# A change to a kernel

A Trainium2 kernel in raw Bass. Each change is traced through the code before it is run; then its result is given, and at the end why.

## The inputs

From the reference program:

~~~python
kernel_name = 'mk_vit_tower_cls_d4_tok_img768_r4_6d49c2'
~~~

The reference program's inputs, by name, type and shape:

~~~text
x: float32 [32, 3, 64, 64]
cls_tok: float32 [1, 1, 192]
L0_tok_W: float32 [192, 768]
L0_tok_b: float32 [192]
L0_attn_wq: float32 [192, 192]
L0_attn_bq: float32 [192]
L0_attn_wk: float32 [192, 192]
L0_attn_bk: float32 [192]
L0_attn_wv: float32 [192, 192]
L0_attn_bv: float32 [192]
L0_attn_wo: float32 [192, 192]
L0_attn_bo: float32 [192]
L0_ffn_gate_w: float32 [192, 16]
L0_ffn_gate_b: float32 [16]
L0_ffn_bias: float32 [16]
L0_ffn_Wu: float32 [16, 192, 128]
L0_ffn_bu: float32 [16, 128]
L0_ffn_Wg: float32 [16, 192, 128]
L0_ffn_bg: float32 [16, 128]
L0_ffn_Wd: float32 [16, 128, 192]
L0_ffn_bd: float32 [16, 192]
L0_ffn_sWu: float32 [192, 128]
L0_ffn_sbu: float32 [128]
L0_ffn_sWg: float32 [192, 128]
L0_ffn_sbg: float32 [128]
L0_ffn_sWd: float32 [128, 192]
L0_ffn_sbd: float32 [192]
L1_attn_w: float32 [1, 576]
L1_ffn_gate_weight: float32 [8, 192]
L1_ffn_gate_bias: float32 [8]
L1_ffn_w1: float32 [8, 128, 192]
L1_ffn_w2: float32 [8, 192, 128]
L1_ffn_w3: float32 [8, 128, 192]
L1_ffn_sw1: float32 [128, 192]
L1_ffn_sw2: float32 [192, 128]
L1_ffn_sw3: float32 [128, 192]
L2_attn_w_qkv: float32 [576, 192]
L2_attn_b_qkv: float32 [576]
L2_attn_w_proj: float32 [192, 192]
L2_attn_b_proj: float32 [192]
L2_ffn_norm_scale: float32 [192]
L2_ffn_gate_w: float32 [16, 192]
L2_ffn_gate_b: float32 [16]
L2_ffn_mlp1_w: float32 [16, 768, 192]
L2_ffn_mlp1_b: float32 [16, 768]
L2_ffn_mlp2_w: float32 [16, 192, 384]
L2_ffn_mlp2_b: float32 [16, 192]
L3_attn_dw_w: float32 [192, 1, 9]
L3_attn_pw_w: float32 [12, 16, 16]
L3_attn_pw_b: float32 [192]
L3_attn_ak_w: float32 [12, 9, 16]
L3_attn_ak_b: float32 [108]
L3_attn_pt_w: float32 [192, 192]
L3_attn_pt_b: float32 [192]
L3_ffn_W1: float32 [8, 768, 192]
L3_ffn_b1: float32 [8, 768]
L3_ffn_W2: float32 [8, 192, 768]
L3_ffn_b2: float32 [8, 192]
L3_ffn_Wr1: float32 [192, 192]
L3_ffn_br1: float32 [192]
L3_ffn_Wr2: float32 [8, 192]
L3_ffn_br2: float32 [8]
~~~

## The kernel

This version passes the check below. Parts that the changes do not touch are left out, as marked.

~~~python
from contextlib import ExitStack
import numpy as np
import concourse.bass as bass
from concourse import mybir
F32 = mybir.dt.float32
F32R = mybir.dt.float32r
BF16 = mybir.dt.bfloat16
I32 = mybir.dt.int32
ALU = mybir.AluOpType
ACT = mybir.ActivationFunctionType
AX = mybir.AxisListType.X
IMAGES, PATCHES = 32, 16
SEQ = PATCHES + 1
TOKENS = IMAGES * SEQ
D = 192
KC = 96
CH = D // KC
PER_TILE = 7
TR = PER_TILE * SEQ
TILES = -(-IMAGES // PER_TILE)
TPAD = TILES * TR
LAST = TOKENS - (TILES - 1) * TR
HALF = TOKENS // 2
FIRST = -(-HALF // TR)
HEADS, HD = 12, 16
HPC = HEADS // CH
# ... lines 27 to 32 stand in the diff
BIG = 2.0 ** 60
GMAX = 17
NEVER, MARK = -3.0e38, 3.0e38
MOE = [
    dict(kind="silu", n=17, pairs=1, routed=16, top=4, groups=8, top_groups=4, shared=1, bias=True),
    dict(kind="silu", n=9, pairs=1, routed=8, top=2, groups=4, top_groups=2, shared=1, bias=False),
    dict(kind="swiglu", n=16, pairs=3, routed=16, top=4, groups=0, top_groups=0, shared=0, bias=True),
    dict(kind="relu", n=8, pairs=3, routed=8, top=2, groups=0, top_groups=0, shared=0, bias=True),
]
for _m in MOE:
# ... lines 43 to 45 left out
    _m["loops"] = (_m["n"] - 1) // 2
MAXP, MAXB = 3, 6
PACKS = {
    "p_tok": [("ind", 128, TPAD), ("tokb", 128, D), ("ident", 128, 128)],
# ... lines 50 to 56 stand in the diff
             ("ptw", 97, CH * D), ("shift", TR, TAPS * TR), ("wr1", KC, CH * D), ("br1", KC, CH),
             ("gw3", 97, CH * 8), ("b2_3", 8, D)],
}
def vit_tower(nc, A, out):
    with ExitStack() as ctx:
        def sb(name, shape, dt=F32):
            return ctx.enter_context(nc.sbuf_tensor(name, shape, dt))
        def sem(name):
            return ctx.enter_context(nc.semaphore(name))
        V = {}
        packs = {}
        for p, items in PACKS.items():
            packs[p] = sb(p, [128, sum(c for _, _, c in items)])
            at = 0
            for name, rows, cols in items:
                V[name] = packs[p][:, at:at + cols]
                at += cols
        def v3(name, a):
            return V[name].rearrange("p (a b) -> p a b", a=a)
        maskA = sb("maskA", [128, TR], BF16)
        maskB = sb("maskB", [128, 4 * TR], BF16)
        h = sb("h", [128, TILES, D])
        xhat = sb("xhat", [128, TILES, D])
        xrms = sb("xrms", [128, TILES, D])
# ... lines 81 to 88 stand in the diff
        hidden_or_scores = sb("hidden_or_scores", [128, 2 * MAXB * TOKENS])
        patches = hidden_or_scores[:, 0:IN_CH * (D + TPAD)].rearrange("p (c r) -> p c r", c=IN_CH)
        n = 2 * HEADS * TR
        kmask = hidden_or_scores[:, 0:n].rearrange("p (b h r) -> p b h r", b=2, h=HEADS)
        prob = hidden_or_scores[:, n:2 * n].rearrange("p (b h r) -> p b h r", b=2, h=HEADS)
        probT = sb("probT", [128, 2, HEADS, TR])
        prod = hidden_or_scores[:, 0:2 * TAPS * D].rearrange("p (b k d) -> p b k d", b=2, k=TAPS)
        vpad_all = sb("vpad", [128, 2 * HEADS * KC + KC])
        vpad = vpad_all[:, 0:2 * HEADS * KC].rearrange("p (b h c) -> p b h c", b=2, h=HEADS)
        smax = sb("smax", [128, HEADS])
        nbias = sb("nbias", [128, 2, HEADS])
# ... lines 100 to 106 stand in the diff
        xpad = sb("xpad", [128, CH, TILES * PER_TILE, LPAD])
        dwc = uT
        fold = sb("fold", [128, TAPS, KC])
        ca = sb("ca", [128, CH, TPAD])
# ... lines 111 to 131 left out
        pick = sb("pick", [128, TILES, 16])
        gpick = sb("gpick", [128, TILES, 8])
        chosen = sb("chosen", [128, TILES, 24])
        largest = sb("largest", [128, TILES, 8])
# ... lines 136 to 143 stand in the diff
        masks_in = sem("masks_in")
        vec = sem("vec_step")
        filled = sem("filled")
        tok_psum = sem("tok_psum")
        ln_ready = sem("ln_ready")
        xT_psum = sem("xT_psum")
        xT_ready = sem("xT_ready")
# ... lines 151 to 158 left out
        s_psum = sem("s_psum")
        smax_ready = sem("smax_ready")
# ... lines 161 to 199 left out
        bias_psum = sem("bias_psum")
# ... lines 201 to 214 left out
        y_psum = sem("y_psum")
        y_added = sem("y_added")
        h_done = sem("h_done")
        stored = sem("stored")
        for L, m in enumerate(MOE):
            prev = MOE[:L]
            m["u0"] = sum(p["n"] * p["units"] for p in prev)
            m["y0"] = sum(p["n"] * 3 for p in prev)
            m["q0"] = sum(p["n"] * p["pairs"] for p in prev)
            m["s0"] = sum(p["n"] * p["units"] for p in prev if p["kind"] == "swiglu")
            for b in range(2):
                m[f"w{b}"] = sum((p["n"] + b) // 2 for p in prev)
                m[f"b{b}"] = sum((p["n"] + b) // 2 for p in prev if p["bias"])
        def x_bank(n, t):
            return (7, 2, 6, 7, 6)[t] if n in (2, 4, 6) else 6 + t % 2
        def weigh(eng, t, part):
            k0, k1 = ((0, TAPS_A), (TAPS_A, TAPS))[part]
            shape = [TR, k1 - k0, HEADS, HD]
            eng.tensor_tensor(prod[0:TR, t % 2, k0:k1, :].rearrange("p k (h d) -> p k h d", d=HD),
                              vtok[0:TR, t, :].rearrange("p (h d) -> p h d", d=HD).unsqueeze(1).broadcast_to(shape),
                              moved[0:TR, k0:k1, t, :].unsqueeze(3).broadcast_to(shape),
                              ALU.mult).then_inc(prod_ready[part], 1)
        def image_half(f):
            mid = TILES * PER_TILE // 2 * SEQ
            return (0, mid) if f == 0 else (mid, TPAD)
        def rows(t):
            return TR if t < TILES - 1 else LAST
        def need(eng, s, n):
            if n > 0:
                eng.wait_ge(s, n)
        block = ctx.enter_context(nc.Block())
        @block.sync
        def _(sp):
# ... lines 248 to 259 left out
            def load_rest(L, e, b):
# ... lines 261 to 271 left out
                else:
                    sp.wait_ge(y_psum, (e - 1) * 3 + m["y0"])
# ... lines 274 to 299 left out
            for t in range(TILES):
                sp.wait_ge(h_done, t + 1)
                sp.dma_start(out[t * TR:t * TR + rows(t), :], h[0:rows(t), t, :]).then_inc(stored, 16)
            sp.wait_ge(stored, 16 * TILES)
        @block.tensor
        def _(pe):
            def bank(i, r=TR, c0=0, c1=512):
                return ps[0:r, i, c0:c1]
# ... lines 308 to 319 left out
            def transpose_x(n, t0, t1):
                for t in range(t0, t1):
                    pe.wait_ge(ln_ready, TILES * n + t + 1)
                    before = [p for p in range(t) if x_bank(n, p) == x_bank(n, t)]
                    if before:
                        pe.wait_ge(xT_ready, TILES * n + before[-1] + 1)
# ... lines 326 to 331 left out
            def attention(a, n):
# ... lines 333 to 335 left out
                def project_qk(t):
                    pe.wait_ge(xT_ready, TILES * n + t + 1)
# ... lines 338 to 350 left out
                def transpose_qk(t):
                    pe.wait_ge(rope_ready, g0 + t + 1)
                    need(pe, h_added, h0 + max(t - 2, 0))
                    need(pe, qkT_ready, g0 + t)
                    for c in range(2 * CH):
                        last = pe.transpose(ps[0:KC, 2, c * TR:(c + 1) * TR],
                                            qk[0:TR, t % 2, c * KC:(c + 1) * KC], V["ident"][0:TR, 0:TR])
                    last.then_inc(qkT_psum, 1)
                def scores(t):
# ... lines 360 to 363 left out
                    for g in range(3):
                        need(pe, exp_ready, 3 * (g0 + t - 1) + g + 1)
                        for c in range(CH):
                            a0, a1 = max(4 * g, HPC * c), min(4 * g + 4, HPC * c + HPC)
                            if a0 < a1:
                                o = bank(3 + g, TR, (a0 - 4 * g) * TR, (a1 - 4 * g) * TR)
# ... lines 370 to 376 stand in the diff
                        if g == 1:
                            pe.wait_ge(xT_ready, TILES * (n + 1) + max(t - 1, 0))
                        if g == 0:
                            pe.wait_ge(xT_ready, TILES * (n + 1))
                        if g == 2:
                            pe.wait_ge(pT0_ready, g0 + t + 1)
                        else:
                            need(pe, pT_ready, 2 * (g0 + t))
                        for i in range(4):
                            last = pe.transpose(ps[0:TR, 6 + g % 2, i * TR:(i + 1) * TR],
                                                prob[0:TR, t % 2, 4 * g + i, :], V["ident"][0:TR, 0:TR])
# ... lines 388 to 396 left out
                def output_projection(t):
                    pe.wait_ge(o_ready, g0 + t + 1)
                    pe.wait_ge(qkT_ready, g0 + min(t + 3, TILES))
                    need(pe, h_added, h0 + t)
                    for c in range(CH):
                        k = KC + c
                        last = pe.matmul(bank(2, TR, 0, D), oT[0:k, c, :], wo[0:k, c, :],
                                         start=(c == 0), stop=(c == 1))
                    last.then_inc(proj_psum, 1)
                def transpose_result(t):
                    pe.wait_ge(ln_ready, TILES * (n + 1) + t + 1)
                    pe.wait_ge(xT_ready, TILES * (n + 1) + t)
                    pe.wait_ge(pT_ready, 2 * (g0 + min(t + 2, TILES)))
                    transpose_tile(n + 1, t, 7)
                transpose_x(n, 0, 2)
                project_qk(0)
                transpose_x(n, 2, TILES)
                pe.wait_ge(xT_ready, TILES * n + 2)
                transpose_qk(0)
                project_qk(1)
                for s in range(TILES + 3):
                    if s < TILES:
                        scores(s)
                    if s >= 3:
                        transpose_result(s - 3)
# ... lines 422 to 430 left out
                        transpose_qk(s + 1)
                    if 0 <= s - 1 < TILES:
                        outputs(s - 1)
            def trilinear(n):
                def scores(t):
                    pe.wait_ge(xT_ready, TILES * n + t + 1)
                    need(pe, tri_exp, t - 1)
                    o = bank(3 + t % 2, TR, 0, TR)
                    pe.matmul(o, maskA[:, :], maskB[:, 0:TR], start=True, stop=False)
                    for c in range(CH):
# ... lines 441 to 447 stand in the diff
                    pe.wait_ge(tri_exp, t + 1)
                    need(pe, triT_ready, t - 1)
                    pe.transpose(ps[0:TR, (5, 2)[t % 2], 0:TR], prob[0:TR, t % 2, 0, :],
                                 V["ident"][0:TR, 0:TR]).then_inc(triT_psum, 1)
                def outputs(t):
                    pe.wait_ge(triT_ready, t + 1)
                    need(pe, h_added, TILES + t - 1)
                    pe.matmul(bank(t % 2, TR, 0, D), probT[0:TR, t % 2, 0, :], xhat[0:TR, t, :],
                              start=True, stop=True).then_inc(trio_psum, 1)
                transpose_x(n, 0, 2)
                pe.wait_ge(packed["p_l1"], 16)
# ... lines 459 to 469 left out
            def convolution(n):
# ... lines 471 to 475 left out
                for f in range(2):
                    a0, a1 = image_half(f)
# ... lines 478 to 483 left out
                for f in range(2):
                    a0, a1 = image_half(f)
                    pe.matmul(bank(f, KC, 0, a1 - a0), v3("pww", CH)[0:KC, 0, :], dwc[0:KC, 0, a0:a1],
                              start=True, stop=True).then_inc(pw_psum, 1)
                def values(t):
                    pe.wait_ge(xT_ready, TILES * (n + 1))
# ... lines 490 to 527 left out
            def mixture(L, n):
# ... lines 529 to 532 left out
                def gate_logits():
                    src = xT
                    pe.wait_ge(xT_ready, TILES * (n + 1))
                    if L == 3:
                        wr1 = v3("wr1", CH)
                        for q in range(CH):
                            for f in range(2):
                                w = TPAD // 2 + f
                                a0 = f * (TPAD // 2)
# ... lines 542 to 546 left out
                        src = rT
# ... lines 548 to 575 left out
                def down(e, b, loads):
# ... lines 577 to 582 left out
                    for k in range(3):
                        if not (isinstance(e, int) and e == 0):
                            pe.wait_ge(y_added, (e - 1) * 3 + (m["y0"] + k + 1))
# ... lines 586 to 591 left out
                        last.then_inc(y_psum, 1)
# ... lines 593 to 605 left out
                if m["bias"]:
                    G = m["n"]
                    at = sum(1 for x in MOE[:L] if x["bias"])
                    pe.wait_ge(cw_ready, L + 1)
                    for t in range(4):
                        last = pe.transpose(bank(7, G, t * TR, (t + 1) * TR), cw[0:TR, t, 0:G], V["ident"][0:TR, 0:TR])
                    last.then_inc(cwT_psum, 1)
                    pe.wait_ge(cwT_ready, 2 * at + 1)
                    pe.transpose(bank(7, G, 0, TR), cw[0:TR, 4, 0:G], V["ident"][0:TR, 0:TR]).then_inc(cwT_psum, 1)
                    pe.wait_ge(cwT_ready, 2 * at + 2)
                    pe.wait_ge(a_used, m["u0"] + m["n"] * U)
                    pe.wait_ge(b_used, m["u0"] + m["n"] * U)
                    for t in range(TILES):
                        last = pe.matmul(bank(t // 2, rows(t), (t % 2) * D, (t % 2 + 1) * D),
                                         cwT[0:G, t * TR:t * TR + rows(t)], V[f"b2_{L}"][0:G, :], start=True, stop=True)
                    last.then_inc(bias_psum, 1)
                e = m["n"] - 1
# ... lines 623 to 629 stand in the diff
            transpose_x(3, 0, FIRST)
            mixture(1, 3)
            pe.wait_ge(packed["p_l2"], 16)
            attention(1, 4)
# ... lines 634 to 639 left out
        def _(sc_):
            act_ = sc_.activation
            def take_tile(n, t, b):
                sc_.wait_ge(xT_psum, TILES * n + t + 1)
                src = ps[0:KC, b, 0:CH * TR].rearrange("p (c r) -> p c r", c=CH)
                r = rows(t)
                a0 = t * TR
                if n == 5:
                    for c in range(CH):
                        scale = V["nscale"][0:KC, c:c + 1]
                        act_(xh[0:KC, c, a0:a0 + r], src[:, c, 0:r], ACT.Copy, scale=scale)
                        last = act_(xT[0:KC, c, a0:a0 + TR], src[:, c, :], ACT.Copy, scale=scale)
                else:
                    if n % 2:
                        act_(xh[0:KC, :, a0:a0 + r], src[:, :, 0:r], ACT.Copy)
                    if n == 2:
# ... lines 656 to 662 stand in the diff
                                 src[:, c, :].rearrange("p (i s) -> p i s", i=PER_TILE), ACT.Copy).then_inc(pad_ready, 1)
                    last = act_(xT[0:KC, :, a0:a0 + TR], src, ACT.Copy)
                last.then_inc(xT_ready, 1)
# ... lines 666 to 676 stand in the diff
                    sc_.wait_ge(v_psum, g0 + t + 1)
                    need(sc_, o_psum, g0 + t - 1)
                    for c in range(CH):
                        w = HPC * (KC + HD)
                        v0 = ((t % 2) * HEADS + c * HPC) * KC
                        last = act_(vpad_all[0:TR, v0:v0 + w].rearrange("p (h d) -> p h d", h=HPC)[:, :, 0:HD],
# ... lines 683 to 689 stand in the diff
                        last = act_(prob[0:TR, t % 2, hh, :], ps[0:TR, 3 + g, i * TR:(i + 1) * TR], ACT.Exp,
                                    bias=nbias[0:TR, t % 2, hh:hh + 1], scale=HD ** -0.5,
                                    accum_out=rowsum[0:TR, t % 2, hh:hh + 1])
                    last.then_inc(exp_ready, 1)
                def take_p(t):
                    need(sc_, o_psum, g0 + t - 1)
                    sc_.wait_ge(pT_psum, 3 * (g0 + t) + 1)
                    act_(probT[0:TR, t % 2, 0:4, :], ps[0:TR, 6, 0:4 * TR].rearrange("p (c r) -> p c r", c=4),
                         ACT.Copy).then_inc(pT0_ready, 1)
# ... lines 699 to 717 left out
                    if s < TILES:
                        exps(s, 2)
            def trilinear():
                for s in range(TILES + 1):
                    if s < TILES:
                        sc_.wait_ge(tri_max, s + 1)
                        need(sc_, triT_psum, s - 1)
                        act_(prob[0:TR, s % 2, 0, :], ps[0:TR, 3 + s % 2, 0:TR], ACT.Exp,
                             bias=nmax[0:TR, s:s + 1], accum_out=psumr[0:TR, s:s + 1]).then_inc(tri_exp, 1)
                    if s >= 1:
                        t = s - 1
                        sc_.wait_ge(triT_psum, t + 1)
                        need(sc_, trio_psum, t - 1)
                        act_(probT[0:TR, t % 2, 0, :], ps[0:TR, (5, 2)[t % 2], 0:TR], ACT.Copy).then_inc(triT_ready, 1)
            def convolution():
                for t in range(TILES):
                    sc_.wait_ge(vt_psum, t + 1)
                    act_(vtok[0:TR, t, :], ps[0:TR, 6 + t % 2, 0:D], ACT.Copy).then_inc(vt_ready, 1)
                sc_.wait_ge(kern_sub, 1)
                act_(kexp[0:TR, :, :], kexp[0:TR, :, :], ACT.Exp).then_inc(kern_exp, 1)
                for b, (k0, k1) in enumerate(((0, TAPS_A), (TAPS_A, TAPS))):
                    sc_.wait_ge(moved_psum, b + 1)
                    n = (k1 - k0) * TILES * HEADS
                    act_(moved[0:TR, k0:k1, :, :].rearrange("p k t h -> p (k t h)"), ps[0:TR, b, 0:n],
                         ACT.Copy).then_inc(moved_ready, 1)
            def split(L, e, b, j, loads):
                m = MOE[L]
                cols = slice(j * 256, (j + 1) * 256)
                sc_.wait_ge(w1_loaded[b], loads * 16)
                if isinstance(e, int) and e < 2:
                    need(sc_, hid_psum, m["u0"])
                else:
                    sc_.wait_ge(hid_psum, (e - 2) * m["units"] + (m["u0"] + 2 * j + 2))
                act_(W1h[0:KC, b, :, cols], W1[0:KC, b, :, cols], ACT.Copy).then_inc(w1_high, 1)
# ... lines 752 to 755 left out
            def mixture(L):
                m = MOE[L]
                P, U, E = m["pairs"], m["units"], m["routed"]
                if L == 3:
                    for q in range(CH):
                        for f in range(2):
                            w = TPAD // 2 + f
                            a0 = f * (TPAD // 2)
                            sc_.wait_ge(r_psum, 2 * q + f + 1)
                            act_(rT[0:KC, q, a0:a0 + w], ps[0:KC, 2 + 2 * q + f, 0:w], ACT.Relu,
                                 bias=V["br1"][0:KC, q:q + 1]).then_inc(r_ready, 1)
                sc_.wait_ge(gate_in, L + 1)
                act_(sc[0:TR, :, 0:E], sc[0:TR, :, 0:E] if L != 1 else lg[0:TR, :, 0:E],
                     ACT.Sigmoid if L == 1 else ACT.Exp).then_inc(gate_out, 1)
                def units(e, b, loads, ahead=True):
                    if m["bias"] and m["kind"] != "swiglu":
                        sc_.wait_ge(biases_loaded[b], (loads + m[f"b{b}"]) * 16)
                    for u in range(U):
                        j, f = u // 2, u % 2
                        U0 = m["u0"] + u
                        if m["kind"] == "silu":
                            sc_.wait_ge(hid_psum, e * U + (U0 + 1))
                            if not (isinstance(e, int) and U0 + e * U < 2):
                                sc_.wait_ge(b_used, e * U + (U0 - 1))
                            bias = biases[:, b, 2 * j:2 * j + 1] if m["bias"] else 0.0
                            act_(gate[:, f, :], ps[:, 2 * f, 0:HALF], ACT.Silu, bias=bias).then_inc(a_used, 1)
                        elif m["kind"] == "relu":
                            sc_.wait_ge(hid_psum, e * U + (U0 + 1))
                            act_(act[:, b, 2 * j, f * HALF:(f + 1) * HALF], ps[:, 2 * f, 0:HALF], ACT.Relu,
                                 bias=biases[:, b, 2 * j:2 * j + 1]).then_inc(a_used, 1)
                        else:
                            sc_.wait_ge(a_used, e * U + (U0 + 1))
                            if not (isinstance(e, int) and u + e * U < 2):
                                sc_.wait_ge(glu_ready, e * U + (u - 1))
                            act_(gsig[:, f, :], gate[:, f, :], ACT.Sigmoid, scale=1.702).then_inc(sig_ready, 1)
# ... lines 791 to 801 left out
                if m["bias"]:
                    G = m["n"]
                    at = sum(1 for x in MOE[:L] if x["bias"])
                    sc_.wait_ge(cwT_psum, 2 * at + 1)
                    act_(cwT[0:G, 0:4 * TR], ps[0:G, 7, 0:4 * TR], ACT.Copy).then_inc(cwT_ready, 1)
                    sc_.wait_ge(cwT_psum, 2 * at + 2)
                    act_(cwT[0:G, 4 * TR:5 * TR], ps[0:G, 7, 0:TR], ACT.Copy).then_inc(cwT_ready, 1)
            take_x(0)
# ... lines 810 to 823 stand in the diff
            take_x(7)
            mixture(3)
        @block.gpsimd
        def _(pool):
            pool.memset(vpad_all[:, :], 0.0).then_inc(filled, 1)
            pool.memset(xpad[:, :, :, :], 0.0).then_inc(filled, 1)
            def attention(a):
                g0 = TILES * a
                def mask_keys(t):
                    pool.wait_ge(qkT_ready, g0 + t + 1)
                    pool.tensor_tensor(kmask[0:KC, t % 2, HPC:, :],
                                       qkT[0:KC, t % 2, CH + 1, :].unsqueeze(1).broadcast_to([KC, HPC, TR]),
                                       V["hmask"][0:KC, :].unsqueeze(2).broadcast_to([KC, HPC, TR]),
                                       ALU.mult).then_inc(kmask_ready[1], 1)
                def normalise(t):
                    pool.wait_ge(rowsum_ready, g0 + t + 1)
                    p = prob[0:TR, t % 2, :, :]
                    pool.tensor_tensor(p, p, rowsum[0:TR, t % 2, :].unsqueeze(2).broadcast_to([TR, HEADS, TR]),
                                       ALU.mult).then_inc(prob_ready, 1)
# ... lines 843 to 854 left out
            def split(L, e, b, j):
# ... lines 856 to 858 left out
                pool.tensor_tensor(W1l[0:KC, b, :, cols], W1[0:KC, b, :, cols],
                                   W1h[0:KC, b, :, cols].bitcast(F32), ALU.subtract).then_inc(w1_low, 1)
# ... lines 861 to 864 left out
            def mixture(L):
                m = MOE[L]
                P, U = m["pairs"], m["units"]
                def units(e, b, ahead=True):
                    for u in range(U):
                        j, f = u // 2, u % 2
                        if m["kind"] == "swiglu":
                            pool.wait_ge(sig_ready, e * U + (u + 1))
                            pool.tensor_tensor(gsig[:, f, :], gate[:, f, :], gsig[:, f, :],
                                               ALU.mult).then_inc(glu_ready, 1)
# ... lines 875 to 886 left out
            pool.tensor_copy(maskA[:, :], V["same_q"]).then_inc(masks_in, 1)
            pool.tensor_copy(maskB[:, :], V["same_k"]).then_inc(masks_in, 1)
# ... lines 889 to 897 left out
            pool.tensor_tensor(fold[0:KC, :, :], v3("pww", CH)[0:KC, 1, :].unsqueeze(1).broadcast_to([KC, TAPS, KC]),
                               v3("dww", CH)[0:KC, 1, :].unsqueeze(2).broadcast_to([KC, TAPS, KC]),
                               ALU.mult).then_inc(folded, 1)
# ... lines 901 to 904 left out
        def _(dve):
            steps = [0]
            def link(ins):
                steps[0] += 1
                ins.then_inc(vec, 1)
                dve.wait_ge(vec, steps[0])
            tt, ts, stt = dve.tensor_tensor, dve.tensor_scalar, dve.scalar_tensor_tensor
            def rsqrt(dst, x, t0, t1):
                y, a = nt[0:TR, 0, t0:t1], nt[0:TR, 1, t0:t1]
                link(ts(nti[0:TR, t0:t1], x.bitcast(I32), 1, None, ALU.logical_shift_right))
                link(ts(y.bitcast(I32), nti[0:TR, t0:t1], -1.0, float(0x5F3759DF + 2 ** 30 - 2 ** 22), ALU.mult, ALU.add))
                for k in range(3):
                    if t1 - t0 == 1:
                        link(stt(out=a, in0=y, scalar=x, in1=y, op0=ALU.mult, op1=ALU.mult))
                    else:
                        link(tt(a, y, y, ALU.mult))
                        link(tt(a, a, x, ALU.mult))
                    link(stt(out=dst if k == 2 else y, in0=a, scalar=1.5, in1=y, op0=ALU.add, op1=ALU.mult))
            def statistics(t0, t1):
                for t in range(t0, t1):
                    last = dve.bn_stats(st[0:TR, t, :], h[0:TR, t, :])
                link(last)
                for t in range(t0, t1):
                    dve.bn_aggr(mv[0:TR, t, :], st[0:TR, t, :]).then_inc(vec, 1)
                    steps[0] += 1
            def low_tokens(L, t0, t1):
                for t in range(t0, t1):
                    dve.wait_ge(xT_ready, TILES * (2 * L + 1) + t + 1)
                    a0, a1 = t * TR, t * TR + rows(t)
                    tt(xl[0:KC, :, a0:a1], xT[0:KC, :, a0:a1], xh[0:KC, :, a0:a1].bitcast(F32),
                       ALU.subtract).then_inc(x_low, 1)
# ... lines 936 to 962 stand in the diff
                sin = V[f"sin{a}"][0:TR, :]
                def rotate(t):
                    src = ps[0:TR, 0, 0:2 * D].rearrange("p (g d) -> p g d", d=HD)
                    r0 = rope[0:TR, 0, :].rearrange("p (g d) -> p g d", d=HD)
                    r1 = rope[0:TR, 1, :].rearrange("p (g d) -> p g d", d=HD)
                    dve.wait_ge(qk_psum, g0 + t + 1)
                    tt(r0, src, cos, ALU.mult)
                    for f in range(2):
                        w = HD // 2
                        last = tt(r1[:, :, f * w:(f + 1) * w], src[:, :, (1 - f) * w:(2 - f) * w],
                                  sin[:, f * w:(f + 1) * w].unsqueeze(1).broadcast_to([TR, 2 * HEADS, w]), ALU.mult)
                    last.then_inc(rope_used, 1)
                    dve.wait_ge(rope_used, g0 + t + 1)
                    need(dve, qkT_psum, g0 + t - 1)
                    tt(qk[0:TR, t % 2, :], rope[0:TR, 0, :], rope[0:TR, 1, :], ALU.add).then_inc(rope_ready, 1)
                    dve.wait_ge(rope_ready, g0 + t + 1)
                def mask_keys(t):
                    dve.wait_ge(qkT_ready, g0 + t + 1)
                    tt(kmask[0:KC, t % 2, 0:HPC, :],
# ... lines 982 to 991 stand in the diff
                def take_p(t):
                    need(dve, o_psum, g0 + t - 1)
                    for g in (1, 2):
                        dve.wait_ge(pT_psum, 3 * (g0 + t) + g + 1)
                        dve.tensor_copy(probT[0:TR, t % 2, 4 * g:4 * g + 4, :],
                                        ps[0:TR, 6 + g % 2, 0:4 * TR].rearrange("p (c r) -> p c r", c=4)).then_inc(pT_ready, 1)
                def take_o(t):
                    dve.wait_ge(o_psum, g0 + t + 1)
                    need(dve, proj_psum, g0 + t)
                    dve.tensor_copy(oT[0:KC, :, :],
                                    ps[0:KC, 1, 0:CH * TR].rearrange("p (c r) -> p c r", c=CH)).then_inc(o_ready, 1)
                def add(t):
                    dve.wait_ge(proj_psum, g0 + t + 1)
                    tt(h[0:TR, t, :], ps[0:TR, 2, 0:D], h[0:TR, t, :], ALU.add).then_inc(h_added, 1)
# ... lines 1006 to 1030 left out
            def trilinear():
                def add(t):
                    dve.wait_ge(trio_psum, t + 1)
                    link(dve.reciprocal(rsum[0:TR, t:t + 1], psumr[0:TR, t:t + 1]))
                    stt(out=h[0:TR, t, :], in0=ps[0:TR, t % 2, 0:D], scalar=rsum[0:TR, t:t + 1],
                        in1=h[0:TR, t, :], op0=ALU.mult, op1=ALU.add).then_inc(h_added, 1)
                    dve.wait_ge(h_added, TILES + t + 1)
                for s in range(TILES + 2):
                    if s < TILES:
                        dve.wait_ge(tri_psum, s + 1)
                        dve.tensor_reduce(nmax[0:TR, s:s + 1], ps[0:TR, 3 + s % 2, 0:TR], AX, ALU.max,
                                          negate=True).then_inc(tri_max, 1)
                    if s >= 2:
                        add(s - 2)
                        statistics(s - 2, s - 1)
                    if s - 2 == FIRST - 1:
                        layernorm(3, 0, FIRST)
                low_tokens(1, 0, FIRST)
                layernorm(3, FIRST, TILES)
                low_tokens(1, FIRST, TILES)
            def convolution():
                dve.wait_ge(pad_ready, CH * TILES)
                dst = dwc[0:KC, 0, :].rearrange("p (i s) -> p i s", s=SEQ)
                w = v3("dww", CH)[0:KC, 0, :]
                link(ts(dst, xpad[0:KC, 0, :, 0:SEQ], w[:, 0:1], None, ALU.mult))
                for k in range(1, TAPS):
                    ins = stt(out=dst, in0=xpad[0:KC, 0, :, k:k + SEQ], scalar=w[:, k:k + 1], in1=dst,
                              op0=ALU.mult, op1=ALU.add)
                    if k < TAPS - 1:
                        link(ins)
                ins.then_inc(dw_ready, 1)
                dve.wait_ge(xT_ready, 7 * TILES)
                for i, (c, f) in enumerate(((1, 0), (1, 1), (0, 0), (0, 1))):
                    a0, a1 = image_half(f)
                    dve.wait_ge(pw_psum, i + 1)
                    stt(out=ca[0:KC, c, a0:a1], in0=ps[0:KC, 2 * c + f, 0:a1 - a0], scalar=V["pwb"][0:KC, c:c + 1],
                        in1=xT[0:KC, c, a0:a1], op0=ALU.add, op1=ALU.mult).then_inc(ca_ready, 1)
# ... lines 1068 to 1085 left out
                def add(t):
                    dve.wait_ge(shift_psum, t + 1)
                    tt(conv[0:TR, :].rearrange("p (h d) -> p h d", d=HD),
                       ps[0:TR, 2 + t % 2, 0:D].rearrange("p (h d) -> p h d", d=HD),
                       rtap[0:TR, t, :].unsqueeze(2).broadcast_to([TR, HEADS, HD]), ALU.mult).then_inc(conv_used, 1)
# ... lines 1091 to 1123 left out
            def gating(L, meanwhile):
                m = MOE[L]
                E = m["routed"]
# ... lines 1127 to 1130 left out
                ins = dve.tensor_copy(l, ps[0:TR, 7, 0:16 * TILES].rearrange("p (t e) -> p t e", e=16)[:, :, 0:E])
                if L == 1:
                    ins.then_inc(gate_in, 1)
                else:
                    link(ins)
                    link(dve.tensor_reduce(mx, l, AX, ALU.max))
                    tt(s, l, wide(mx, E), ALU.subtract).then_inc(gate_in, 1)
                meanwhile()
                if L >= 2:
# ... lines 1140 to 1144 left out
                    tt(cw[0:TR, :, 0:E], r, wide(sm, E), ALU.mult).then_inc(cw_ready, 1)
# ... lines 1146 to 1166 left out
                if L == 0:
                    stt(out=out_, in0=p, scalar=2.5, in1=s, op0=ALU.mult, op1=ALU.mult).then_inc(cw_ready, 1)
                else:
# ... lines 1170 to 1173 left out
                    tt(out_, r, wide(sm, E), ALU.mult).then_inc(cw_ready, 1)
                dve.wait_ge(cw_ready, L + 1)
            def mixture(L):
# ... lines 1177 to 1180 left out
                def units(e, b, loads):
                    if m["bias"]:
                        dve.wait_ge(biases_loaded[b], (loads + m[f"b{b}"]) * 16)
                    if m["kind"] == "swiglu":
                        ts(lin_bias[:, b, :], biases[:, b, 1::2], 1.0, None, ALU.add).then_inc(lin_bias_ready, 1)
                        dve.wait_ge(lin_bias_ready, e + 1)
                    def last_factor(u):
                        j, f = u // 2, u % 2
                        dve.wait_ge(glu_ready, e * U + (u + 1))
                        stt(out=act[:, b, j, f * HALF:(f + 1) * HALF], in0=lin[:, f, :], scalar=-6.0,
                            in1=gsig[:, f, :], op0=ALU.max, op1=ALU.mult).then_inc(act_ready, 1)
                    for u in range(U):
                        j, f = u // 2, u % 2
                        U0 = m["u0"] + u
                        if m["kind"] == "silu":
                            dve.wait_ge(a_used, e * U + (U0 + 1))
                            bias = biases[:, b, 2 * j + 1:2 * j + 2] if m["bias"] else 0.0
                            stt(out=act[:, b, j, f * HALF:(f + 1) * HALF], in0=ps[:, 2 * f + 1, 0:HALF], scalar=bias,
                                in1=gate[:, f, :], op0=ALU.add, op1=ALU.mult).then_inc(b_used, 1)
# ... lines 1200 to 1203 left out
                        else:
# ... lines 1205 to 1209 left out
                            ts(gate[:, f, :], ps[:, 2 * f, 0:HALF], biases[:, b, 2 * j:2 * j + 1], 7.0,
                               ALU.add, ALU.min).then_inc(a_used, 1)
                            ts(lin[:, f, :], ps[:, 2 * f + 1, 0:HALF], lin_bias[:, b, j:j + 1], 8.0,
                               ALU.add, ALU.min).then_inc(b_used, 1)
                            if u >= 1:
                                dve.wait_ge(b_used, e * U + U0)
                                last_factor(u - 1)
                    if m["kind"] == "swiglu":
                        dve.wait_ge(b_used, e * U + (m["u0"] + U))
# ... lines 1219 to 1227 stand in the diff
                                       scalar=cw[0:r, t, bass.ds(e, 1)], in1=h[0:r, t, :], op0=ALU.mult, op1=ALU.add)
                        last.then_inc(y_added, 1)
                        if final and L < 3 and k == 0:
                            dve.wait_ge(y_added, e * 3 + (m["y0"] + 1))
                            statistics(0, 2)
                            layernorm(2 * L + 2, 0, 2)
                    if final and L < 3:
                        dve.wait_ge(y_added, e * 3 + (m["y0"] + 3))
# ... lines 1236 to 1244 left out
                    units(2 * i + 2, 1, i + 2)
                    add(2 * i + 1)
                n = m["n"]
                if m["tail"]:
# ... lines 1249 to 1263 stand in the diff
            link(dve.memset(ca[96:97, :, :], 1.0))
            for t0, t1 in ((0, 2), (2, TILES)):
                for t in range(t0, t1):
                    dve.wait_ge(tok_psum, t + 1)
                    last = dve.tensor_copy(h[0:TR, t, :], ps[0:TR, t, 0:D])
                link(last)
                statistics(t0, t1)
                if t0 == 0:
# ... lines 1272 to 1276 left out
            dve.wait_ge(packed["p_l1"], 16)
# ... lines 1278 to 1287 left out
def chunks(w, bias=None):
# ... lines 1289 to 1299 left out
def layout(I):
    f = np.float32
    S = {}
# ... lines 1303 to 1310 left out
    S["ind"] = ind.reshape(128, TPAD)
    S["tokb"] = np.zeros((128, D), f)
    S["tokb"][0] = I["L0_tok_b"]
    S["tokb"][1] = I["cls_tok"].reshape(D)
    S["ident"] = np.eye(128, dtype=f)
    S["wqkv0"] = chunks(np.concatenate([I["L0_attn_wq"].T, I["L0_attn_wk"].T, I["L0_attn_wv"].T], 1),
                        np.concatenate([I["L0_attn_bq"], I["L0_attn_bk"], I["L0_attn_bv"]]))
    S["wo0"] = chunks(I["L0_attn_wo"].T, I["L0_attn_bo"])
    frac = 2.0 * np.arange(4, dtype=f) / HD
    inv0 = np.concatenate([1.0 / (f(10000.0) ** frac), np.zeros(4, f)]).astype(f)
    S["cos0"], S["sin0"] = rope_table(inv0)
    S["hmask"] = np.repeat(np.eye(HPC, dtype=f), HD, 0)
    S["gw0"] = chunks(I["L0_ffn_gate_w"], I["L0_ffn_gate_b"])
    S["gb0"] = np.broadcast_to(I["L0_ffn_bias"], (128, 16))
# ... lines 1325 to 1331 stand in the diff
    S["wo1"] = chunks(I["L2_attn_w_proj"].T, I["L2_attn_b_proj"])
    inv1 = (1.0 / f(10000.0) ** (np.arange(0, HD, 2, dtype=f) / HD)).astype(f)
    S["cos1"], S["sin1"] = rope_table(inv1)
    S["nscale"] = I["L2_ffn_norm_scale"].reshape(CH, KC).T
    S["gw2"] = chunks(I["L2_ffn_gate_w"].T, I["L2_ffn_gate_b"])
    S["b2_2"] = I["L2_ffn_mlp2_b"]
    S["dww"] = I["L3_attn_dw_w"].reshape(CH, KC, TAPS).transpose(1, 0, 2).reshape(KC, CH * TAPS)
    pw = np.zeros((KC, CH, KC), f)
    ak = np.zeros((97, CH, TAPS, HPC), f)
    for c in range(CH):
        for i in range(HPC):
            hh = c * HPC + i
            pw[i * HD:(i + 1) * HD, c, i * HD:(i + 1) * HD] = I["L3_attn_pw_w"][hh].T
            ak[i * HD:(i + 1) * HD, c, :, i] = I["L3_attn_ak_w"][hh].T
# ... lines 1346 to 1362 left out
    S["same_q"], S["same_k"] = mA, np.tile(mB, (1, 4))
    O = {"patches": patches}
    for p, items in PACKS.items():
        blob = np.zeros((128, sum(c for _, _, c in items)), f)
        at = 0
        for name, rows, cols in items:
# ... lines 1369 to 1378 left out
    a0 = with_shared(I["L0_ffn_sWu"], I["L0_ffn_Wu"]).transpose(0, 2, 1)
    g0 = with_shared(I["L0_ffn_sWg"], I["L0_ffn_Wg"]).transpose(0, 2, 1)
# ... lines 1381 to 1408 left out
~~~

## The check

Each version is built for the chip and then run in the instruction-level simulator with its race detector on. The run must end, and the outputs must be finite and agree with the reference within bounds. A version can fail by a data race, a semaphore race, a deadlock, NaN or inf, wrong values, a read of memory that it has not written, or a refusal by the build. The simulator fills memory that was never written with NaN and refuses most reads of bytes that still belong to an earlier tile.

## Change 1, to the kernel above

~~~diff
--- before.py
+++ after.py
@@ -27,6 +27,7 @@
 TAPS = 9
 PAD = (TAPS - 1) // 2
 LPAD = SEQ + TAPS - 1
+FILLS = 6
 TAPS_A = 5
 IN_CH = 768 // 128
 EPS = 1e-5
@@ -50,7 +51,7 @@
     "p_l0": [("wqkv0", 97, CH * 3 * D), ("wo0", 97, CH * D), ("cos0", 128, HD), ("sin0", 128, HD),
              ("same_q", 128, TR), ("same_k", 128, 4 * TR), ("hmask", KC, HPC), ("gw0", 97, CH * 16), ("gb0", 128, 16),
              ("b2_0", 17, D)],
-    "p_l1": [("w1v", KC, CH), ("w2v", KC, CH), ("w3v", KC, CH), ("ones", KC, TR), ("gw1", 97, CH * 8), ("gb1", 128, 8)],
+    "p_l1": [("w1v", KC, CH), ("w2v", KC, CH * TR), ("w3v", KC, CH), ("gw1", 97, CH * 8), ("gb1", 128, 8)],
     "p_l2": [("wqkv1", 97, CH * 3 * D), ("wo1", 97, CH * D), ("cos1", 128, HD), ("sin1", 128, HD),
              ("nscale", KC, CH), ("gw2", 97, CH * 16), ("b2_2", 16, D)],
     "p_l3": [("dww", KC, CH * TAPS), ("pww", KC, CH * KC), ("pwb", KC, CH), ("akw", 97, CH * TAPS * HPC),
@@ -81,8 +82,8 @@
         xT = sb("xT", [128, CH, TPAD])
         st = sb("st", [128, TILES, 6])
         mv = sb("mv", [128, TILES, 2])
-        nt = sb("nt", [128, 4, TILES])
-        nti = sb("nti", [128, TILES], I32)
+        nt = sb("nt", [128, 4, 2 * TILES])
+        nti = sb("nti", [128, 2 * TILES], I32)
         rope = sb("rope", [128, 2, 2 * D])
         qk = sb("qk", [128, 2, 2 * D])
         qkT = sb("qkT", [128, 2, 2 * CH, TR])
@@ -100,7 +101,6 @@
         rowsum = sb("rowsum", [128, 2, HEADS])
         oT = sb("oT", [128, CH, TR])
         uT = sb("uT", [128, CH, TPAD])
-        aT = sb("aT", [128, CH, TPAD])
         nmax = sb("nmax", [128, TILES])
         psumr = sb("psumr", [128, TILES])
         rsum = sb("rsum", [128, TILES])
@@ -136,8 +136,9 @@
         s5 = sb("s5", [128, 2, TILES])
         biases = sb("biases", [128, 2, 2 * MAXP])
         lin_bias = sb("lin_bias", [128, 2, MAXP])
-        rT = aT
+        rT = sb("rT", [128, CH, TPAD])
         cwT = sb("cwT", [128, TPAD])
+        spare = sb("spare", [128, 1])
         ps = ctx.enter_context(nc.psum_tensor("ps", [128, 8, 512], F32))
         packed = {p: sem("loaded_" + p) for p in PACKS}
         patches_in = [sem(f"patches_in{c}") for c in range(IN_CH)]
@@ -370,7 +371,7 @@
                                 pe.matmul(o, maskA[:, :], maskB[:, 0:(a1 - a0) * TR], start=True, stop=False)
                                 last = pe.matmul(o, qkT[0:KC, t % 2, c, :], kmask[0:KC, t % 2, a0:a1, :],
                                                  start=False, stop=True)
-                    last.then_inc(s_psum, 1)
+                        last.then_inc(s_psum, 1)
                 def transpose_p(t):
                     pe.wait_ge(prob_ready, g0 + t + 1)
                     for g in range(3):
@@ -441,7 +442,7 @@
                         pe.matmul(o, uT[0:KC, c, t * TR:(t + 1) * TR], xT[0:KC, c, t * TR:(t + 1) * TR],
                                   start=False, stop=False)
                     for c in range(CH):
-                        last = pe.matmul(o, aT[0:KC, c, t * TR:(t + 1) * TR], V["ones"][0:KC, :],
+                        last = pe.matmul(o, xT[0:KC, c, t * TR:(t + 1) * TR], v3("w2v", CH)[0:KC, c, :],
                                          start=False, stop=(c == 1))
                     last.then_inc(tri_psum, 1)
                 def transpose_p(t):
@@ -623,7 +624,7 @@
                 down(e, (e + 1) % 2, m[f"w{(e + 1) % 2}"] + e // 2 + 1)
             tokens()
             pe.wait_ge(packed["p_l0"], 16)
-            pe.wait_ge(filled, 5)
+            pe.wait_ge(filled, FILLS)
             attention(0, 0)
             mixture(0, 1)
             trilinear(2)
@@ -656,7 +657,6 @@
                         for c in range(CH):
                             act_(uT[0:KC, c, a0:a0 + TR], src[:, c, :], ACT.Identity,
                                  scale=V["w3v"][0:KC, c:c + 1], bias=V["w1v"][0:KC, c:c + 1])
-                            act_(aT[0:KC, c, a0:a0 + TR], src[:, c, :], ACT.Copy, scale=V["w2v"][0:KC, c:c + 1])
                     if n == 6:
                         for c in range(CH):
                             act_(xpad[0:KC, c, t * PER_TILE:(t + 1) * PER_TILE, PAD:PAD + SEQ],
@@ -666,11 +666,13 @@
             def take_x(n):
                 for t in range(TILES):
                     take_tile(n, t, x_bank(n, t))
+            def fetch_exp():
+                act_(spare[:, :], spare[:, :], ACT.Exp)
             def attention(a, n):
                 g0 = TILES * a
                 def take_qk(t):
                     sc_.wait_ge(qkT_psum, g0 + t + 1)
-                    need(sc_, s_psum, g0 + t - 1)
+                    need(sc_, s_psum, 3 * (g0 + t - 1))
                     act_(qkT[0:KC, t % 2, :, :], ps[0:KC, 2, 0:2 * CH * TR].rearrange("p (c r) -> p c r", c=2 * CH),
                          ACT.Copy).then_inc(qkT_ready, 1)
                 def take_v(t):
@@ -683,7 +685,7 @@
                                     ps[0:TR, 1, c * KC:(c + 1) * KC].rearrange("p (h d) -> p h d", h=HPC), ACT.Copy)
                     last.then_inc(v_ready, 1)
                 def exps(t, g):
-                    sc_.wait_ge(smax_ready, g0 + t + 1)
+                    sc_.wait_ge(smax_ready, 3 * (g0 + t) + g + 1)
                     need(sc_, pT_psum, 3 * (g0 + t - 1))
                     for i in range(4):
                         hh = 4 * g + i
@@ -810,14 +812,18 @@
             attention(0, 0)
             mixture(0)
             sc_.wait_ge(packed["p_l1"], 16)
+            sc_.wait_ge(filled, FILLS)
+            fetch_exp()
             take_x(2)
             trilinear()
             first_splits(1)
             take_x(3)
             mixture(1)
+            fetch_exp()
             take_x(4)
             attention(1, 4)
             mixture(2)
+            fetch_exp()
             take_x(6)
             first_splits(3)
             convolution()
@@ -936,27 +942,22 @@
             def layernorm(n, t0, t1):
                 dve.wait_ge(vec, steps[0])
                 x, rstd = nt[0:TR, 2, t0:t1], nt[0:TR, 3, t0:t1]
+                if n == 5:
+                    x, rstd = nt[0:TR, 2, 0:2], nt[0:TR, 3, 0:2]
+                    ts(x[:, 0:1], mv[0:TR, t0:t1, 1], EPS, -0.5, ALU.add, ALU.mult)
+                    link(ts(x[:, 1:2], mv[0:TR, t0:t1, 1], -0.5 * (1 + EPS), -0.5 * EPS * EPS, ALU.mult, ALU.add))
+                    rsqrt(rstd, x, 0, 2)
+                    ts(xrms[0:TR, t0, :], h[0:TR, t0, :], mv[0:TR, t0, 0:1], rstd[:, 1:2],
+                       ALU.subtract, ALU.mult).then_inc(ln_ready, 1)
+                    link(ts(xhat[0:TR, t0, :], h[0:TR, t0, :], mv[0:TR, t0, 0:1], rstd[:, 0:1],
+                            ALU.subtract, ALU.mult))
+                    link(tt(h[0:TR, t0, :], h[0:TR, t0, :], xhat[0:TR, t0, :], ALU.add))
+                    return
                 link(ts(x, mv[0:TR, t0:t1, 1], EPS, -0.5, ALU.add, ALU.mult))
                 rsqrt(rstd, x, t0, t1)
                 for t in range(t0, t1):
-                    ins = ts(xhat[0:TR, t, :], h[0:TR, t, :], mv[0:TR, t, 0:1], rstd[:, t - t0:t - t0 + 1],
-                             ALU.subtract, ALU.mult)
-                    if n == 5:
-                        last = ins
-                    else:
-                        ins.then_inc(ln_ready, 1)
-                if n == 5:
-                    link(last)
-                    for t in range(t0, t1):
-                        last = dve.tensor_tensor_reduce(xrms[0:TR, t, :], xhat[0:TR, t, :], xhat[0:TR, t, :],
-                                                        1.0, 0.0, ALU.mult, ALU.add, s5[0:TR, 0, t:t + 1])
-                    link(last)
-                    link(ts(x, s5[0:TR, 0, t0:t1], -0.5 / D, -0.5 * EPS, ALU.mult, ALU.add))
-                    rsqrt(rstd, x, t0, t1)
-                    for t in range(t0, t1):
-                        ts(xrms[0:TR, t, :], xhat[0:TR, t, :], rstd[:, t - t0:t - t0 + 1], None,
-                           ALU.mult).then_inc(ln_ready, 1)
-                    link(tt(h[0:TR, t0:t1, :], h[0:TR, t0:t1, :], xhat[0:TR, t0:t1, :], ALU.add))
+                    ts(xhat[0:TR, t, :], h[0:TR, t, :], mv[0:TR, t, 0:1], rstd[:, t - t0:t - t0 + 1],
+                       ALU.subtract, ALU.mult).then_inc(ln_ready, 1)
             def attention(a, n):
                 g0 = TILES * a
                 cos = V[f"cos{a}"][0:TR, :].unsqueeze(1).broadcast_to([TR, 2 * HEADS, HD])
@@ -982,10 +983,17 @@
                        qkT[0:KC, t % 2, CH, :].unsqueeze(1).broadcast_to([KC, HPC, TR]),
                        V["hmask"][0:KC, :].unsqueeze(2).broadcast_to([KC, HPC, TR]), ALU.mult).then_inc(kmask_ready[0], 1)
                 def maxima(t):
-                    dve.wait_ge(s_psum, g0 + t + 1)
-                    s3 = ps[0:TR, 3:6, 0:4 * TR].rearrange("p b (i k) -> p b i k", i=4)
-                    link(dve.tensor_reduce(smax[0:TR, :].rearrange("p (b i) -> p b i", b=3), s3, AX, ALU.max))
-                    ts(nbias[0:TR, t % 2, :], smax[0:TR, :], -HD ** -0.5, None, ALU.mult).then_inc(smax_ready, 1)
+                    for g in range(4):
+                        if g < 3:
+                            dve.wait_ge(s_psum, 3 * (g0 + t) + g + 1)
+                            dve.tensor_reduce(smax[0:TR, 4 * g:4 * g + 4],
+                                              ps[0:TR, 3 + g, 0:4 * TR].rearrange("p (i k) -> p i k", i=4),
+                                              AX, ALU.max).then_inc(vec, 1)
+                            steps[0] += 1
+                        if g >= 1:
+                            dve.wait_ge(vec, steps[0] - (g < 3))
+                            ts(nbias[0:TR, t % 2, 4 * g - 4:4 * g], smax[0:TR, 4 * g - 4:4 * g], -HD ** -0.5, None,
+                               ALU.mult).then_inc(smax_ready, 1)
                 def invert_sums(t):
                     dve.wait_ge(exp_ready, 3 * (g0 + t + 1))
                     dve.reciprocal(rowsum[0:TR, t % 2, :], rowsum[0:TR, t % 2, :]).then_inc(rowsum_ready, 1)
@@ -1219,9 +1227,14 @@
                         last_factor(U - 1)
                 def add(e, first=False, final=False):
                     for k in range(3):
-                        dve.wait_ge(y_psum, e * 3 + (m["y0"] + k + 1))
                         if not first:
                             dve.wait_ge(y_added, e * 3 + (m["y0"] + k - 2))
+                        if final and m["bias"]:
+                            for t in range(2 * k, min(2 * k + 2, TILES)):
+                                r = rows(t)
+                                last = tt(h[0:r, t, :], ps[0:r, k, (t % 2) * D:(t % 2 + 1) * D], h[0:r, t, :], ALU.add)
+                            link(last)
+                        dve.wait_ge(y_psum, e * 3 + (m["y0"] + k + 1))
                         for t in range(2 * k, min(2 * k + 2, TILES)):
                             r = rows(t)
                             last = stt(out=h[0:r, t, :], in0=ps[0:r, 4 + k, (t % 2) * D:(t % 2 + 1) * D],
@@ -1249,15 +1262,10 @@
                     units(n - 1, 0, n // 2)
                     add(n - 2)
                 if m["bias"]:
-                    at = sum(1 for x in MOE[:L] if x["bias"])
-                    dve.wait_ge(bias_psum, at + 1)
-                    dve.wait_ge(y_added, m["y0"] + 3 * (n - 1))
-                    for t in range(TILES):
-                        r = rows(t)
-                        last = tt(h[0:r, t, :], ps[0:r, t // 2, (t % 2) * D:(t % 2 + 1) * D], h[0:r, t, :], ALU.add)
-                    link(last)
+                    dve.wait_ge(bias_psum, 1 + sum(1 for x in MOE[:L] if x["bias"]))
                 add(n - 1, final=True)
                 dve.wait_ge(y_added, m["y0"] + 3 * n)
+            dve.memset(spare[:, :], 0.0).then_inc(filled, 1)
             dve.memset(xT[96:97, :, :], 1.0).then_inc(filled, 1)
             dve.memset(oT[96:97, :, :], 1.0).then_inc(filled, 1)
             dve.memset(rT[96:97, :, :], 1.0).then_inc(filled, 1)
@@ -1325,7 +1333,7 @@
     S["b2_0"] = np.concatenate([I["L0_ffn_sbd"][None], I["L0_ffn_bd"]])
     for i, name in enumerate(["w1v", "w2v", "w3v"]):
         S[name] = I["L1_attn_w"][0, i * D:(i + 1) * D].reshape(CH, KC).T
-    S["ones"] = np.ones((KC, TR), f)
+    S["w2v"] = np.repeat(S["w2v"], TR, 1)
     S["gw1"] = chunks(I["L1_ffn_gate_weight"].T)
     S["gb1"] = np.broadcast_to(I["L1_ffn_gate_bias"], (128, 8))
     S["wqkv1"] = chunks(I["L2_attn_w_qkv"].T, I["L2_attn_b_qkv"])
~~~

### Trace

1. The hunks, in order.
- `FILLS = 6` is added.
- Pack `p_l1`: `w2v` widens from CH to `CH * TR` columns and `ones` goes.
- `nt` and `nti` double to `2 * TILES` columns.
- `aT` is removed, `rT` becomes its own buffer, and `spare` [128, 1] is added.
- `s_psum` is incremented once per group g, banks 3 to 5.
- The trilinear matmul takes `xT` and `w2v` in place of `aT` and `ones`.
- PE waits `filled` at FILLS.
- ACT loses the `aT` write, gains `fetch_exp`, and counts `s_psum` and `smax_ready` by threes.
- DVE `layernorm` has a new n == 5 branch over `mv`, `xrms`, `xhat`, `h`.
- `maxima` is split by group.
- `add` takes in the bias addition (PSUM banks 0 to 2), and the block in front of the last `add` shrinks to one wait.
- `spare` gets a memset; the host repeats `w2v`.

2. Constants: IMAGES 32, SEQ 17, TR 119, TILES 5, FIRST ceil(272/119) = 3, LAST 68. SBUF growth is (238 - 2 - 119) × 4 = 468 bytes for the pack, 80 for `nt`, 20 for `nti`, 4 for `spare`; `rT` replaces `aT` at equal size. The growth is small and the total cannot be formed.

3. Does `w2v` have the right layout? `reshape(CH, KC).T` gives [96, 2]; `np.repeat(..., TR, 1)` gives 119 copies of chunk 0, then 119 of chunk 1. `v3("w2v", CH)[0:KC, c, :]` picks chunk c, 119 wide. The term becomes the sum over features of `xT[q]` times w2, constant over keys, which is what `aT` times ones gave. PE has `pe.wait_ge(packed["p_l1"], 16)` in `trilinear`, and `scores` waits `xT_ready`, raised by the last write of the tile. Both operands are fp32 in SBUF. This closes.

4. Does `filled` reach 6? The Pool memsets of `vpad_all` and `xpad` make 2, the DVE memsets of `spare`, `xT`, `oT`, `rT` make 4. The printed waits ask for the total, 6, so no subset of increments can meet them.

5. `fetch_exp` reads `spare` after ACT's `sc_.wait_ge(filled, FILLS)`, so it is written: exp(0) = 1, then e, then about 15.2, all finite. The second call reads what the first wrote. Between them ACT runs `take_x(2)`, raising `xT_ready`, and `trilinear` on ACT waits `tri_max`, which DVE raises only after PE has waited on that `xT_ready`. The Trainium skill gives ScalarE a strict FIFO queue, so that later increment stands behind the first write. Closed by `sc_.wait_ge(tri_max, s + 1)`.

6. `s_psum` by threes. Tile 0 of attention 0: groups raise it to 1, 2, 3. `maxima` waits 3*(g0+t)+g+1, so 1, 2, 3; for the last tile of attention 1, g0 = 5, t = 4, it waits 28, 29, 30, and PE has raised 30 in all. `take_qk` at t = 2 needs 3*(0+2-1) = 3, tile 0's scores complete, so slot 0 of `qkT` is free.

7. Inside `maxima`: at g = 1 two reductions are counted and the wait is `steps[0] - 1`, so reduction 0 is complete. At g = 2 the wait covers reduction 1. At g = 3 it is `steps[0]`, covering reduction 2. `smax_ready` rises three times per tile and `exps` waits 3*(g0+t)+g+1, matching the slice just written.

8. Can ACT and DVE meet in a score bank? ACT reads bank 3+g only after `smax_ready` for g, which follows the reduction of bank 3+g; DVE is then in a later bank. PE refills bank 3+g at t+1 only after `exp_ready` for (t, g). `nbias` slot t % 2 at t = 2: `s_psum` for tile 2 follows PE's wait on `exp_ready` of tile 1, which on ACT follows tile 0's exps. No collision.

9. `layernorm` n == 5. The mean of xhat² is v/(v+eps), so the composed scale is 1/sqrt((v+eps)(v/(v+eps)+eps)) = 1/sqrt(v(1+eps)+eps²). The second column is -0.5 times that, as coded. `rsqrt(rstd, x, 0, 2)` works two wide, and column 0 gives `xhat`, column 1 `xrms`. The addition into `h` follows the link on `xhat`. The branch handles only tile t0; its callers are in left-out lines. `transpose_result(t)` waits for one tile at a time and `rsqrt` has a one-column branch, which fits single-tile calls, but the call itself is not printed.

10. `add` with the bias. For layer 0, n = 17, the last e = 16, y0 = 0. The waits on `y_added` are 46, 47, 48 for k = 0, 1, 2; count 46 is expert 15's k = 0 addition, so the same tiles of `h` are complete. The bias matmul puts tile t in `bank(t // 2, ...)`, columns (t % 2)*D; `add` reads `ps[0:r, k, ...]` for t in 2k, 2k+1. Same bank and columns. `link(last)` precedes the `stt` that rereads `h`. The values are right if banks 0 to 2 stay intact until k = 2.

11. Do they stay intact? Before the change all five bias tiles were read and linked ahead of `add(n - 1, final=True)`. Now bank 2 (tile 4, columns 0 to 191) is read only in the k = 2 pass. Between k = 0 and k = 1 stands `if final and L < 3 and k == 0:` with `statistics(0, 2)` and `layernorm(2 * L + 2, 0, 2)`. For L = 0 that raises `ln_ready` for n = 2, tiles 0 and 1, to TILES*2 + 2 = 12.

12. Who waits for 12? After `mixture(0, 1)` PE runs `trilinear(2)`, which begins with `transpose_x(n, 0, 2)`. For t = 1 it waits `ln_ready` 12; `x_bank(2, 1)` is (7, 2, 6, 7, 6)[1] = 2. Tile 0 has bank 7, so `before` is empty and there is no `xT_ready` wait. The transpose writes bank 2; the consumer `take_tile` reads CH*TR = 238 columns of that bank, rows 0 to 95, overlapping the bias of tile 4 in rows 0 to 67 and columns 0 to 191.

13. Does anything else hold PE back? The final `down(e, ...)` needs `y_added` of expert 15 and can finish before DVE reaches its final k = 1. `transpose_x` has only the `ln_ready` wait and the empty `before`; the `transpose_tile` body is left out. No printed line makes PE wait for the k = 2 pass. DVE still has to do the bias and weighted additions for k = 1 in between, so PE has ample time to write first. The Trainium skill's PSUM page adds that two engines in one bank and quadrant at once collide. The suspicion stands: PE's write and DVE's later read of `ps[0:r, 2, ...]` are unordered.

14. Layer 2 repeats it with n = 6, whose tile 1 is also bank 2, subject to left-out lines of `convolution`. Layer 1 has no bias. Layer 3 has no early `layernorm`, since L < 3 fails.

15. Weighing: the score split, the trilinear rewrite, the RMS algebra and the fill counts close. The bias move fails at the end of layer 0: the early `ln_ready` releases a transpose into bank 2 while tile 4's bias there is unread. Wrong numbers for the last tile would follow, but the unordered PSUM access is met first, so a data race is forecast.

Verdict before the run: it fails with a data race (chance of passing: 5 in 100).

### Result

The version failed with a data race.

~~~text
PsumBankConflict: PSUM bank conflict (core 0): DVE READ(ps) and the earlier PE WRITE(ps) both use PSUM bank 2, partitions 0-31, and nothing orders them: the earlier instruction is PE instruction #782 and engine DVE is only synchronized with PE instructions through #777.
Prior Instruction I-1092 :  PE Matmult out=[dt.float32@ps_set+1143:[[4096, 96], [1, 119]]] in=[dt.float32@p_tok_set+787:[[915, 119], [1, 119]], dt.float32@xhat_set+288:[[960, 119], [1, 96]]] start_tensor_calc=True stop_tensor_calc=True is_transpose=True tile_size=(128, 128) tile_position=(0, 0)  update:S[xT_psum]++1
Current Instruction I-5631 : DVE TensorTensor wait:S[y_added]>=48 out=[dt.float32@h_set+768:[[960, 68], [1, 192]]] in=[dt.float32@ps_set+1024:[[4096, 68], [1, 192]], dt.float32@h_set+768:[[960, 68], [1, 192]]] op=AluOpType.add  update:S[vec_step]++1
~~~

## Trying a fix

Steps 11 to 13 found it: PE #782 is the `xhat` transpose into bank 2, and DVE's tile-4 bias read, waiting `y_added` 48, knows PE only through #777. Bank 2 can be read before the early `layernorm`; reading it in the k = 0 pass also covers layer 2.

~~~diff
--- before.py
+++ after.py
@@ -1230,8 +1230,10 @@
                         if not first:
                             dve.wait_ge(y_added, e * 3 + (m["y0"] + k - 2))
-                        if final and m["bias"]:
-                            for t in range(2 * k, min(2 * k + 2, TILES)):
+                        if final and m["bias"] and k < 2:
+                            if k == 0:
+                                dve.wait_ge(y_added, e * 3 + m["y0"])
+                            for t in ((0, 1, 4), (2, 3))[k]:
                                 r = rows(t)
-                                last = tt(h[0:r, t, :], ps[0:r, k, (t % 2) * D:(t % 2 + 1) * D], h[0:r, t, :], ALU.add)
+                                last = tt(h[0:r, t, :], ps[0:r, t // 2, (t % 2) * D:(t % 2 + 1) * D], h[0:r, t, :], ALU.add)
                             link(last)
                         dve.wait_ge(y_psum, e * 3 + (m["y0"] + k + 1))
~~~

Tile 4's bias is read and linked before `ln_ready` can reach 12, so the transpose into bank 2 follows the read. The new wait, 48 in layer 0, counts all increments of the preceding experts, so tile 4 of `h` is complete and the wait can be met. Bank 1 stays for k = 1; layer 0 reuses it only after `tri_max`, layer 2 likely after later tiles. The unprinted calls of `layernorm` for n = 5 remain the main risk. Chance of passing: 80 in 100.

The patched version passed the check.

The pass bears out that reading bank 2 ahead of the early `layernorm` cures the fault reported in layer 0; layer 2 runs the same lines, and no fault is reported there either. The patched version was not run on a chip. Bank 1 in layer 2 was a guess at left-out lines, marked likely. Given up: tile 4's bias addition now stands in front of that `layernorm`. The pass-by-pass split remains for banks 0 and 1.

## Why change 1 failed

Another engine may overwrite what a PSUM bank holds only after the last read of it, and the signal that hands bank 2 to PE here is `ln_ready`. Before the change, all five bias tiles were read and linked before `add(n - 1, final=True)`, hence before its early `layernorm`. The Trainium skill's PSUM page makes two engines in the same bank and quadrant at one time an error with wrong data; the overwritten bias would be wrong even without a collision, so a chip could return wrong outputs (not run).

The trace in hindsight. Steps 11 and 12 decided it. Step 13 held too: it rested partly on the left-out `transpose_tile` body, and the message settles that doubt. Its remark "PE has ample time to write first" was an estimate that this run bore out, since the message lists PE's write as the earlier instruction; the checker objects to the missing order.

Step 9 rested on unprinted callers of `layernorm` for n = 5. The patched version keeps that branch, so its simulator pass covers the values there. Step 14's doubt about n = 6 is not settled by the message, which stops at layer 0; the patched version reads tile 4's bias ahead of that `layernorm` too, and passes.

To carry over. When a read is moved to a later place, list every signal raised between the old and new place, and check what the engines released by it write before a wait orders them behind the moved read. In PSUM, check by bank and quadrant, and count the other engines' reads too.
